# A change to a kernel

A Trainium2 kernel in Tile for eight cores. Each change is traced through the code before it is run; then its result is given, and at the end why.

## The inputs

From the reference program:

~~~python
kernel_name = 'mk_cond_seq_d2_seqx_r2_0f648b'
~~~

The reference program's inputs, by name, type and shape, before any split over the cores:

~~~text
x: bfloat16 [8, 512, 512]
fside_BxS_0: bfloat16 [8, 512]
cond_1024: bfloat16 [8, 512]
L0_cond_Wq: bfloat16 [512, 512]
L0_cond_bq: bfloat16 [512]
L0_cond_Wk: bfloat16 [512, 512]
L0_cond_bk: bfloat16 [512]
L0_cond_Wv: bfloat16 [512, 512]
L0_cond_bv: bfloat16 [512]
L0_cond_W1: bfloat16 [512, 2048]
L0_cond_b1: bfloat16 [2048]
L0_cond_W2: bfloat16 [2048, 512]
L0_cond_b2: bfloat16 [512]
L0_cond_Wc: bfloat16 [1024, 3072]
L0_cond_bc: bfloat16 [3072]
L0_cond_ln1_g: bfloat16 [512]
L0_cond_ln1_b: bfloat16 [512]
L0_cond_ln2_g: bfloat16 [512]
L0_cond_ln2_b: bfloat16 [512]
L1_cond_norm1_g: bfloat16 [512]
L1_cond_norm1_b: bfloat16 [512]
L1_cond_Wq: bfloat16 [512, 512]
L1_cond_Wk: bfloat16 [512, 512]
L1_cond_Wv: bfloat16 [512, 512]
L1_cond_Wo: bfloat16 [512, 512]
L1_cond_norm2_g: bfloat16 [512]
L1_cond_norm2_b: bfloat16 [512]
L1_cond_W1: bfloat16 [512, 2048]
L1_cond_W2: bfloat16 [2048, 512]
L1_cond_ada_W: bfloat16 [512, 3072]
L1_cond_ada_b: bfloat16 [3072]
~~~

## The kernel

This version passes the check below.

~~~python
import numpy as np
import ml_dtypes
from concourse import bass, mybir
AF = mybir.ActivationFunctionType
ALU = mybir.AluOpType
AX = mybir.AxisListType
BF = mybir.dt.bfloat16
F32 = mybir.dt.float32
I32 = mybir.dt.int32
ALL = ("core_a", "core_b", "hbm")
GROUPS = [list(range(8))]
EPS = 1e-5
def input_shard_spec():
    return {
        "x": (ALL, None, None),
        "L0_cond_Wc": (None, ALL),
        "L0_cond_bc": (ALL,),
        "L1_cond_ada_W": (None, ALL),
        "L1_cond_ada_b": (ALL,),
    }
def _constants():
    ident = np.eye(128, dtype=np.float32)
    rot = np.zeros((128, 128), np.float32)
    for h in range(4):
        for j in range(16):
            rot[32 * h + 2 * j + 1, 32 * h + j] = -1.0
            rot[32 * h + 2 * j, 32 * h + 16 + j] = 1.0
    inv = 1.0 / 10000.0 ** (np.arange(0, 32, 2, dtype=np.float32) / 32)
    fr = np.outer(np.arange(512, dtype=np.float32), inv)
    emb = np.concatenate([fr, fr], -1)
    cos = np.tile(np.cos(emb).T, (4, 1))
    sin = np.tile(np.sin(emb).T, (4, 1))
    sel = np.zeros((2, 128, 128), np.float32)
    one = np.zeros((2, 128, 32), np.float32)
    blk = np.zeros((128, 32), np.float32)
    for e in range(2):
        one[e, :, 16 * e:16 * e + 16] = 1.0
        for h in range(4):
            sel[e, 32 * h + 16 * e, 32 * h:32 * h + 32] = 1.0
    for h in range(4):
        blk[32 * h:32 * h + 32, 8 * h:8 * h + 8] = 1.0
    return np.concatenate([ident, rot, cos, sin, sel[0], sel[1], one[0], one[1], blk], 1).astype(ml_dtypes.bfloat16)
def kernel(tc, ins, outs):
    nc = tc.nc
    out = outs[0]
    V, S, G, T = nc.vector, nc.scalar, nc.gpsimd, nc.tensor
    from contextlib import ExitStack
    with ExitStack() as es:
        wp = es.enter_context(tc.sbuf_pool(name="wp", bufs=1))
        ap_ = es.enter_context(tc.sbuf_pool(name="ap", bufs=1))
        rp = es.enter_context(tc.sbuf_pool(name="rp", bufs=2))
        pp = es.enter_context(tc.psum_pool(name="pp", bufs=1))
        ps2 = es.enter_context(tc.psum_pool(name="ps2", bufs=2))
        mmn = [0]
        def mm_tile(dt=F32, shape=(128, 512), n=4):
            mmn[0] += 1
            return pp.tile(list(shape), dt, name=f"mm{mmn[0] % n}")
        cst = wp.tile([128, 1632], BF, name="cst")
        tcr = wp.tile([16, 512], BF, name="tcr")
        wc = wp.tile([128, 8, 384], BF, name="wc")
        ada = wp.tile([128, 4, 384], BF, name="ada")
        xin = wp.tile([128, 4, 512], BF, name="xin")
        b2row = wp.tile([1, 512], BF, name="b2row")
        cdr = nc.inline_tensor(_constants(), name="kconst")
        def wtile(name, kt, n, tag=None):
            return wp.tile([128, kt, n], BF, name=tag or "w_" + name)
        def wload(t, name, eng, step=None):
            kt = t.shape[1]
            src = ins[name][:, :].rearrange("(k p) n -> p k n", p=128)
            step = step or kt
            for a in range(0, kt, step):
                eng.dma_start(t[:, a:a + step, :], src[:, a:a + step, :])
            return t
        wz = ap_.tile([128, 640], BF, name="wz")
        V.memset(wz[:], 0.0)
        wzp = mm_tile()
        for i in range(14):
            T.matmul(wzp[:], wz[:, 0:128], wz[:, 128:640], start=True, stop=True)
        nc.sync.dma_start(tcr[0:8, :], ins["fside_BxS_0"][:, :])
        nc.scalar.dma_start(tcr[8:16, :], ins["cond_1024"][:, :])
        nc.sync.dma_start(cst[:, 0:128], cdr[:, 0:128])
        voff = {}
        def vload(names, nm, eng):
            rows = sum(ins[n].shape[0] // 128 for n in names)
            t = wp.tile([rows, 128], BF, name="vr" + nm)
            r = 0
            for n in names:
                k = ins[n].shape[0] // 128
                voff[n] = (nm, r)
                eng.dma_start(t[r:r + k, :], ins[n][:].rearrange("(k p) -> k p", p=128))
                r += k
            return t
        vra = vload(["L0_cond_bc", "L0_cond_ln1_g", "L0_cond_ln1_b", "L0_cond_bq", "L0_cond_bv"], "a", nc.gpsimd)
        xv = ins["x"][0, :, :].rearrange("(t p) d -> p t d", p=128)
        wcv = ins["L0_cond_Wc"][:, :].rearrange("(k p) n -> p k n", p=128)
        nc.scalar.dma_start(xin[:, 0:2, :], xv[:, 0:2, :])
        wq0 = wload(wtile("L0_cond_Wq", 4, 512), "L0_cond_Wq", nc.sync, 2)
        nc.scalar.dma_start(wc[:, 0:2, :], wcv[:, 0:2, :])
        nc.scalar.dma_start(wc[:, 2:4, :], wcv[:, 2:4, :])
        nc.sync.dma_start(wc[:, 4:6, :], wcv[:, 4:6, :])
        nc.sync.dma_start(wc[:, 6:8, :], wcv[:, 6:8, :])
        wk0 = wload(wtile("L0_cond_Wk", 4, 512), "L0_cond_Wk", nc.sync, 2)
        nc.sync.dma_start(xin[:, 2:4, :], xv[:, 2:4, :])
        wv0 = wload(wtile("L0_cond_Wv", 4, 512), "L0_cond_Wv", nc.sync, 1)
        wload(ada, "L1_cond_ada_W", nc.sync, 1)
        vrb = vload(["L1_cond_ada_b", "L0_cond_ln2_g", "L0_cond_ln2_b", "L1_cond_norm1_g", "L1_cond_norm1_b",
                     "L1_cond_norm2_g", "L1_cond_norm2_b", "L0_cond_b1"], "b", nc.sync)
        nc.sync.dma_start(b2row[:], ins["L0_cond_b2"][:].unsqueeze(0))
        w10 = wload(wtile("L0_cond_W1", 4, 2048), "L0_cond_W1", nc.sync, 1)
        nc.sync.dma_start(cst[:, 128:1632], cdr[:, 128:1632])
        w20 = wload(wtile("L0_cond_W2", 16, 512), "L0_cond_W2", nc.sync, 4)
        wq1 = wload(wtile("L1_cond_Wq", 4, 512, "w_L0_cond_Wq"), "L1_cond_Wq", nc.sync)
        wk1 = wload(wtile("L1_cond_Wk", 4, 512, "w_L0_cond_Wk"), "L1_cond_Wk", nc.sync)
        wv1 = wload(wtile("L1_cond_Wv", 4, 512, "w_L0_cond_Wv"), "L1_cond_Wv", nc.sync)
        wo1 = wload(wtile("L1_cond_Wo", 4, 512, "wc"), "L1_cond_Wo", nc.sync)
        w21 = wload(wtile("L1_cond_W2", 16, 512), "L1_cond_W2", nc.sync, 4)
        w11 = wload(wtile("L1_cond_W1", 4, 2048), "L1_cond_W1", nc.sync, 1)
        ident = cst[:, 0:128]
        rotm = cst[:, 128:256]
        cosT = cst[:, 256:768]
        sinT = cst[:, 768:1280]
        sel = [cst[:, 1280:1408], cst[:, 1408:1536]]
        onesel = [cst[:, 1536:1568], cst[:, 1568:1600]]
        blk = cst[:, 1600:1632]
        ones = ap_.tile([64, 128], BF, name="ones")
        G.memset(ones[:], 1.0)
        tcp = mm_tile(BF, (128, 4, 16))
        for i in range(4):
            T.transpose(tcp[:, i, :], tcr[:, 128 * i:128 * i + 128], ident[0:16, 0:16])
        tcT = ap_.tile([128, 4, 16], BF, name="tcT")
        V.tensor_copy(tcT[:], tcp[:])
        vcols = {}
        def vtrans(vr, nm):
            rows = vr.shape[0]
            vps = mm_tile(BF, (128, rows))
            T.transpose(vps[:], vr[:], ident[0:rows, 0:rows])
            vcols[nm] = ap_.tile([128, rows], F32, name="vcol" + nm)
            V.tensor_copy(vcols[nm][:], vps[:])
        def vc(name, k=4):
            nm, r = voff[name]
            return vcols[nm][:, r:r + k]
        def exchange(cps, bias, l):
            ccm = ap_.tile([128, 8, 3], F32, name=f"ccm{l}")
            V.tensor_tensor(ccm[:], cps[:].rearrange("p n b -> p b n"),
                            bias.unsqueeze(1).to_broadcast([128, 8, 3]), ALU.add)
            cca = ap_.tile([128, 8, 3], F32, name=f"cca{l}")
            with tc.collective(replica_groups=GROUPS, shared_outs=[cca[:]], sems=1) as cc:
                (recv,) = cc.sems
                inc = cc.remote_dma_broadcast_einops(cca[:], ccm[:], remote_sem=recv,
                                                     rearrange="R P S F -> S P R F")
                cc.wait_inc(recv, inc, acquire=[cca[:]])
            return cca
        vtrans(vra, "a")
        cps = mm_tile(F32, (128, 3, 8))
        for n in range(3):
            for k in range(8):
                T.matmul(cps[:, n, :], wc[:, k, 128 * n:128 * n + 128],
                         tcT[:, k % 4, (0 if k < 4 else 8):(8 if k < 4 else 16)],
                         start=k == 0, stop=k == 7)
        cnds = {0: exchange(cps, vc("L0_cond_bc", 3), 0)}
        def chunk(l, i):
            return cnds[l][:].rearrange("p s n -> p (s n)")[:, 4 * i:4 * i + 4]
        def affine(l, gi, bi, gname, bname, nm):
            ab = ap_.tile([128, 2, 4], F32, name="ab_" + nm)
            sc = ap_.tile([128, 4], F32, name="sc_" + nm)
            V.tensor_scalar(sc[:], chunk(l, gi), 1.0, None, ALU.add)
            V.scalar_tensor_tensor(ab[:, 0, :], sc[:], 0.0625, vc(gname), ALU.mult, ALU.mult)
            V.tensor_tensor(ab[:, 1, :], sc[:], vc(bname), ALU.mult)
            V.tensor_tensor(ab[:, 1, :], ab[:, 1, :], chunk(l, bi), ALU.add)
            return ab
        def ln_begin():
            return rp.tile([128, 2, 2, 6], F32, name="st", bufs=3)
        def ln_end(st, nch, xs):
            mv = rp.tile([128, 2, 2], F32, name="mv")
            for t in range(2):
                V.bn_aggr(mv[:, t, :], st[:, t, 0:nch, :].rearrange("p a b -> p (a b)"))
            vh = rp.tile([128, 2], F32, name="vh")
            y = rp.tile([128, 2], F32, name="y")
            t1 = rp.tile([128, 2], F32, name="t1")
            V.tensor_scalar(vh[:], mv[:, :, 1], EPS, None, ALU.add)
            V.tensor_scalar(y[:].bitcast(I32), vh[:].bitcast(I32), -0.5, float(0x5F3759DF), ALU.mult, ALU.add)
            for c in (3.0, 12.0):
                V.tensor_tensor(t1[:], y[:], y[:], ALU.mult)
                V.tensor_tensor(t1[:], t1[:], vh[:], ALU.mult)
                V.scalar_tensor_tensor(y[:], t1[:], c, y[:], ALU.subtract, ALU.mult)
            zs = []
            for t in range(2):
                z = rp.tile([128, 512], BF, name="z", bufs=4)
                V.tensor_scalar(z[:], xs[t], mv[:, t, 0:1], y[:, t:t + 1], ALU.subtract, ALU.mult)
                zs.append(z)
            return zs
        def to_feat(zs, ab, dst, hh, n=4):
            for u in range(2):
                tp = mm_tile(BF, (128, 2, 256), n)
                for t in range(2):
                    for i in range(2):
                        T.transpose(tp[:, i, 128 * t:128 * t + 128],
                                    zs[t][:, 128 * (2 * u + i):128 * (2 * u + i) + 128], ident)
                for i in range(2):
                    f = 2 * u + i
                    d = dst[:, f, 256 * hh:256 * hh + 256]
                    if u == 0 or n < 4:
                        V.tensor_scalar(d, tp[:, i, :], ab[:, 0, f:f + 1], ab[:, 1, f:f + 1], ALU.mult, ALU.add)
                    else:
                        S.activation(d, tp[:, i, :], AF.Identity, bias=ab[:, 1, f:f + 1], scale=ab[:, 0, f:f + 1])
        def bcast(col, nm):
            cb = rp.tile([128, 4], BF, name="cb")
            V.tensor_copy(cb[:], col)
            bp = mm_tile()
            for i in range(4):
                T.matmul(bp[:, 128 * i:128 * i + 128], cb[:, i:i + 1].to_broadcast([128, 128]), ident,
                         start=True, stop=True)
            t = ap_.tile([128, 512], BF, name=nm)
            S.copy(t[:], bp[:])
            return t
        zs0 = []
        for hh in range(2):
            st = ln_begin()
            for t in range(2):
                V.bn_stats(st[:, t, 0, :], xin[:, 2 * hh + t, :])
            zs0.append(ln_end(st, 1, [xin[:, 2 * hh + t, :] for t in range(2)]))
        def wtrans(w, nm):
            wt = ap_.tile([128, 4, 512], BF, name=nm)
            for j in range(4):
                tp = mm_tile(BF, (128, 4, 128))
                for i in range(4):
                    T.transpose(tp[:, i, :], w[:, i, 128 * j:128 * j + 128], ident)
                (V.tensor_copy if j % 2 == 0 else S.copy)(wt[:, j, :], tp[:].rearrange("p a b -> p (a b)"))
            return wt
        wqT = wtrans(wq0, "wqT")
        wkT = wtrans(wk0, "wkT")
        bqc = ap_.tile([128, 4], BF, name="bqc")
        V.tensor_copy(bqc[:], vc("L0_cond_bq"))
        mw = ap_.tile([128, 4, 512], BF, name="mw")
        for i in range(4):
            mp = mm_tile()
            for j in range(4):
                T.matmul(mp[:], wqT[:, j, 128 * i:128 * i + 128], wkT[:, j, :], start=j == 0, stop=j == 3)
            (V.tensor_copy if i % 2 == 0 else S.copy)(mw[:, i, :], mp[:])
        up = mm_tile(F32, (128, 4))
        for i in range(4):
            for j in range(4):
                T.matmul(up[:, i:i + 1], wkT[:, j, 128 * i:128 * i + 128], bqc[:, j:j + 1],
                         start=j == 0, stop=j == 3)
        uc = ap_.tile([128, 4], F32, name="uc")
        sc0 = 1.0 / float(np.sqrt(np.float32(512)))
        V.tensor_scalar(uc[:], up[:], sc0, None, ALU.mult)
        ab1 = affine(0, 1, 2, "L0_cond_ln1_g", "L0_cond_ln1_b", "l0a")
        hT = ap_.tile([128, 4, 512], BF, name="hT")
        for hh in range(2):
            to_feat(zs0[hh], ab1, hT, hh)
        gT = ap_.tile([128, 4, 512], BF, name="gT")
        for i in range(4):
            gp = mm_tile()
            for j in range(4):
                T.matmul(gp[:], mw[:, j, 128 * i:128 * i + 128], hT[:, j, :], start=j == 0, stop=j == 3)
            if i % 2 == 0:
                V.tensor_scalar(gT[:, i, :], gp[:], sc0, uc[:, i:i + 1], ALU.mult, ALU.add)
            else:
                S.activation(gT[:, i, :], gp[:], AF.Identity, bias=uc[:, i:i + 1], scale=sc0)
        a1b = bcast(chunk(0, 0), "a1b")
        abv = rp.tile([128, 4], F32, name="abv")
        V.tensor_tensor(abv[:], chunk(0, 0), vc("L0_cond_bv"), ALU.mult)
        abvb = bcast(abv[:], "abvb")
        xb = [ap_.tile([128, 512], F32, name=f"xb{t}") for t in range(4)]
        for t in range(4):
            G.tensor_tensor(xb[t][:], xin[:, t, :], abvb[:], ALU.add)
        rinv = ap_.tile([128, 4], F32, name="rinv")
        v0 = ap_.tile([128, 4, 512], BF, name="v0")
        prs = []
        def l0_scores(t):
            sp = mm_tile()
            for j in range(4):
                T.matmul(sp[:], gT[:, j, 128 * t:128 * t + 128], hT[:, j, :], start=j == 0, stop=j == 3)
            nm = rp.tile([128, 1], F32, name="nm")
            V.reduce_max(nm[:], sp[:], axis=AX.X, negate=True)
            pr = rp.tile([128, 512], BF, name="pr", bufs=4)
            rs = rp.tile([128, 1], F32, name="rs")
            S.activation(pr[:], sp[:], AF.Exp, bias=nm[:], accum_out=rs[:])
            V.reciprocal(rinv[:, t:t + 1], rs[:])
            prs.append(pr)
        def l0_v(t):
            vp = ps2.tile([128, 512], F32, name="s2")
            for j in range(4):
                T.matmul(vp[:], hT[:, j, 128 * t:128 * t + 128], wv0[:, j, :], start=j == 0, stop=j == 3)
            V.tensor_tensor(v0[:, t, :], vp[:], a1b[:], ALU.mult)
        pTs = []
        def l0_pt(t):
            tp = mm_tile(BF, (128, 4, 128))
            for k in range(4):
                T.transpose(tp[:, k, :], prs[t][:, 128 * k:128 * k + 128], ident)
            pT = ap_.tile([128, 4, 128], BF, name=f"pT{t}")
            S.copy(pT[:], tp[:])
            pTs.append(pT)
        l0_v(0)
        l0_scores(0)
        l0_v(1)
        l0_scores(1)
        l0_v(2)
        l0_scores(2)
        l0_v(3)
        l0_scores(3)
        l0_pt(0)
        l0_pt(1)
        gdum = ap_.tile([128, 1], F32, name="gdum")
        S.activation(gdum[:], prs[3][:, 0:1], AF.Gelu)
        h2T = ap_.tile([128, 4, 512], BF, name="h2T")
        def l0_pv(hh):
            st = ln_begin()
            for t in (2 * hh, 2 * hh + 1):
                op = mm_tile()
                for k in range(4):
                    T.matmul(op[:], pTs[t][:, k, :], v0[:, k, :], start=k == 0, stop=k == 3)
                V.scalar_tensor_tensor(xb[t][:], op[:], rinv[:, t:t + 1], xb[t][:], ALU.mult, ALU.add)
                V.bn_stats(st[:, t % 2, 0, :], xb[t][:])
            return ln_end(st, 1, [xb[2 * hh + t][:] for t in range(2)])
        vtrans(vrb, "b")
        ab2 = affine(0, 4, 5, "L0_cond_ln2_g", "L0_cond_ln2_b", "l0b")
        zsa = l0_pv(0)
        l0_pt(2)
        l0_pt(3)
        to_feat(zsa, ab2, h2T, 0)
        zsb = l0_pv(1)
        a2b = bcast(chunk(0, 3), "a2b")
        to_feat(zsb, ab2, h2T, 1)
        th = ap_.tile([128, 4, 8], F32, name="th")
        S.activation(th[:], tcT[:, :, 8:16], AF.Tanh, scale=0.5)
        V.tensor_scalar(th[:], th[:], 0.5, 0.5, ALU.mult, ALU.add)
        sil = ap_.tile([128, 4, 8], BF, name="sil")
        V.tensor_tensor(sil[:], th[:], tcT[:, :, 8:16], ALU.mult)
        cps1 = mm_tile(F32, (128, 3, 8))
        for n in range(3):
            for k in range(4):
                T.matmul(cps1[:, n, :], ada[:, k, 128 * n:128 * n + 128], sil[:, k, :],
                         start=k == 0, stop=k == 3)
        cnds[1] = exchange(cps1, vc("L1_cond_ada_b", 3), 1)
        h1T = ap_.tile([128, 16, 512], BF, name="h1T")
        nb1, b1o = voff["L0_cond_b1"]
        def mlp1(w, src, hh, bias):
            for f4 in range(4):
                fp = ps2.tile([128, 4, 256], F32, name="s2")
                for q in range(4):
                    f = 4 * f4 + q
                    for j in range(4):
                        T.matmul(fp[:, q, :], w[:, j, 128 * f:128 * f + 128], src[:, j, 256 * hh:256 * hh + 256],
                                 start=j == 0, stop=j == 3)
                    if bias:
                        S.activation(h1T[:, f, 256 * hh:256 * hh + 256], fp[:, q, :], AF.Gelu,
                                     bias=vcols[nb1][:, b1o + f:b1o + f + 1])
                if not bias:
                    S.activation(h1T[:, 4 * f4:4 * f4 + 4, 256 * hh:256 * hh + 256], fp[:], AF.Gelu)
        mlp1(w10, h2T, 0, True)
        mlp1(w10, h2T, 1, True)
        ab3 = affine(1, 1, 0, "L1_cond_norm1_g", "L1_cond_norm1_b", "l1a")
        ab4 = affine(1, 4, 3, "L1_cond_norm2_g", "L1_cond_norm2_b", "l1b")
        gm1 = bcast(chunk(1, 2), "gm1")
        gm2 = bcast(chunk(1, 5), "gm2")
        for k in range(4):
            G.tensor_tensor(wo1[:, k, :], wo1[:, k, :], gm1[:], ALU.mult)
        for k in range(16):
            G.tensor_tensor(w21[:, k, :], w21[:, k, :], gm2[:], ALU.mult)
        xnT = ap_.tile([128, 4, 512], BF, name="wqT")
        edum = ap_.tile([128, 1], F32, name="edum")
        v1 = ap_.tile([128, 4, 512], BF, name="wkT")
        attT = ap_.tile([128, 4, 512], BF, name="mw")
        qrT = ap_.tile([128, 4, 512], BF, name="hT")
        krT = ap_.tile([128, 4, 512], BF, name="gT")
        safe = ap_.tile([128, 6], F32, name="safe")
        sc1 = float(32 ** -0.5)
        LIM = 80.0 / sc1
        A, B, ALLC = slice(0, 256), slice(256, 512), slice(0, 512)
        def l0_mlp2(hh):
            st = ln_begin()
            for t in (2 * hh, 2 * hh + 1):
                op = mm_tile()
                T.matmul(op[:], ones[0:1, :], b2row[:], start=True, stop=False)
                for f in range(16):
                    T.matmul(op[:], h1T[:, f, 128 * t:128 * t + 128], w20[:, f, :], start=False, stop=f == 15)
                gb = rp.tile([128, 512], BF, name="gb")
                for c in range(2):
                    cs = slice(256 * c, 256 * c + 256)
                    S.activation(gb[:, cs], op[:, cs], AF.Gelu)
                    V.tensor_tensor(gb[:, cs], gb[:, cs], a2b[:, cs], ALU.mult)
                    V.tensor_tensor(xb[t][:, cs], gb[:, cs], xb[t][:, cs], ALU.add)
                    V.bn_stats(st[:, t % 2, c, :], xb[t][:, cs])
            if hh == 1:
                S.activation(edum[:], gb[:, 511:512], AF.Exp, scale=0.0)
            return ln_end(st, 2, [xb[2 * hh + t][:] for t in range(2)])
        NB = [4]
        def proj(w, g, cs, eng, dst=None):
            n = cs.stop - cs.start
            qp = mm_tile(F32, (128, n), NB[0])
            for j in range(4):
                T.matmul(qp[:], w[:, j, 128 * g:128 * g + 128], xnT[:, j, cs], start=j == 0, stop=j == 3)
            qb = dst
            if qb is None:
                qb = rp.tile([128, n], BF, name="qb", bufs=5)
                o = qb[:]
            else:
                o = qb[:, cs]
            (S.copy if eng is S else V.tensor_copy)(o, qp[:])
            return qb
        def rope(qb, dst, cs, fast):
            n = cs.stop - cs.start
            rpp = mm_tile(F32, (128, n), NB[0])
            T.matmul(rpp[:], rotm, qb[:], start=True, stop=True)
            ta = rp.tile([128, n], BF, name="ta", bufs=3)
            tb = rp.tile([128, n], BF, name="tb", bufs=3)
            E = V if fast else G
            V.tensor_tensor(tb[:], rpp[:], sinT[:, cs], ALU.mult)
            V.tensor_tensor(ta[:], qb[:], cosT[:, cs], ALU.mult)
            E.tensor_tensor(dst[:, cs], ta[:], tb[:], ALU.add)
            sq = rp.tile([128, n], BF, name="sq", bufs=3)
            if fast:
                S.activation(sq[:], dst[:, cs], AF.Square)
            else:
                G.tensor_tensor(sq[:], dst[:, cs], dst[:, cs], ALU.mult)
            return sq
        fls = {}
        def check(key, sqs, prior, col):
            n = sqs[0].shape[1]
            m = 32 * len(sqs)
            nq = mm_tile(F32, (128, n), NB[0])
            for e, sq in enumerate(sqs):
                T.matmul(nq[32 * e:32 * e + 32, :], blk, sq[:], start=True, stop=True, tile_position=(0, 32 * e))
            mx = rp.tile([m, 1], F32, name=f"mx{m}")
            V.reduce_max(mx[:], nq[0:m, :], axis=AX.X)
            fl = rp.tile([m, 1], BF, name=f"fl{key}", bufs=1)
            V.tensor_scalar(fl[:], mx[:], LIM, None, ALU.is_gt)
            fls[key] = fl
            seq = [fls[p] for p in prior] + [fl]
            for i, f in enumerate(seq):
                T.matmul(nq[:, 0:1], ones[0:f.shape[0], :], f[:], start=i == 0, stop=i == len(seq) - 1)
            V.tensor_scalar(safe[:, col:col + 1], nq[:, 0:1], 0.5, sc1, ALU.is_lt, ALU.mult)
        def vproj(t):
            vp = ps2.tile([128, 512], F32, name="s2")
            for j in range(4):
                T.matmul(vp[:], xnT[:, j, 128 * t:128 * t + 128], wv1[:, j, :], start=j == 0, stop=j == 3)
            S.copy(v1[:, t, :], vp[:])
        class St:
            pass
        H = [St(), St()]
        for h_ in H:
            h_.ps = {}
        last = St()
        def scores(hh, g, kp):
            qs = B if hh else A
            scol = {(0, 0, 0): 4, (1, 0, 0): 5, (1, 0, 1): 5}.get((hh, g, kp), g)
            pes = []
            for pr in range(2):
                sp = ps2.tile([128, 2, 2, 256], F32, name="s2")
                for kk in range(2):
                    k = 2 * kp + kk
                    for hl in range(2):
                        h = 2 * pr + hl
                        T.matmul(sp[:, hl, kk, :], krT[32 * h:32 * h + 32, g, 128 * k:128 * k + 128],
                                 qrT[32 * h:32 * h + 32, g, qs], start=True, stop=True)
                pe = rp.tile([128, 2, 2, 256], BF, name="pe", bufs=6)
                S.activation(pe[:], sp[:], AF.Exp, scale=safe[:, scol:scol + 1])
                pes.append(pe)
            last.pe = pes[1]
            return pes
        def pvsum(hh, g, kp, pes):
            e = g % 2
            hf = H[hh]
            if kp == 0:
                hf.pv = pp.tile([128, 256], F32, name="mm2")
                if e == 0:
                    hf.sm = pp.tile([128, 256], F32, name="mm3")
            for kk in range(2):
                k = 2 * kp + kk
                for h in range(4):
                    T.matmul(hf.pv[32 * h:32 * h + 32, :], v1[:, k, 128 * g + 32 * h:128 * g + 32 * h + 32],
                             pes[h // 2][:, h % 2, kk, :], start=k == 0, stop=k == 3, tile_position=(0, 32 * h))
                for h in range(4):
                    T.matmul(hf.sm[32 * h:32 * h + 32, :], onesel[e], pes[h // 2][:, h % 2, kk, :],
                             start=k == 0 and e == 0, stop=k == 3 and e == 1, tile_position=(0, 32 * h))
            if kp == 1:
                pvs = rp.tile([128, 256], F32, name="pvs", bufs=4)
                V.tensor_copy(pvs[:], hf.pv[:])
                hf.ps[g] = pvs
                if e == 1:
                    hf.sms = rp.tile([128, 256], F32, name="sms")
                    V.tensor_copy(hf.sms[:], hf.sm[:])
        def normalise(hh, p):
            hf = H[hh]
            qs = B if hh else A
            rib = rp.tile([128, 256], BF, name="rib")
            with nc.allow_low_precision(reason="softmax normaliser feeds a bf16 product"):
                V.reciprocal(rib[:], hf.sms[:])
            for gg in (2 * p, 2 * p + 1):
                bc = mm_tile(F32, (128, 256), 2)
                T.matmul(bc[:], sel[gg % 2], rib[:], start=True, stop=True)
                V.tensor_tensor(attT[:, gg, qs], hf.ps[gg][:], bc[:], ALU.mult)
        def wo(st, t, n):
            op = mm_tile(n=n)
            for g in range(4):
                T.matmul(op[:], attT[:, g, 128 * t:128 * t + 128], wo1[:, g, :], start=g == 0, stop=g == 3)
            for c in range(2):
                cs = slice(256 * c, 256 * c + 256)
                V.tensor_tensor(xb[t][:, cs], op[:, cs], xb[t][:, cs], ALU.add)
                V.bn_stats(st[:, t % 2, c, :], xb[t][:, cs])
        zs = l0_mlp2(0)
        to_feat(zs, ab3, xnT, 0)
        zs = l0_mlp2(1)
        qa, ka = proj(wq1, 0, A, S), proj(wk1, 0, A, S)
        vproj(0)
        sqa = [rope(qa, qrT[:, 0, :], A, True), rope(ka, krT[:, 0, :], A, True)]
        vproj(1)
        qkb = {1: [rp.tile([128, 512], BF, name="qb", bufs=5) for _ in range(2)]}
        proj(wq1, 1, A, S, qkb[1][0])
        proj(wk1, 1, A, S, qkb[1][1])
        check("a", sqa, [], 4)
        to_feat(zs, ab3, xnT, 1)
        P = {}
        P[0] = scores(0, 0, 0)
        sqk = rope(proj(wk1, 0, B, V), krT[:, 0, :], B, True)
        check("b", [sqk], ["a"], 0)
        P[1] = scores(0, 0, 1)
        proj(wq1, 1, B, V, qkb[1][0])
        proj(wk1, 1, B, V, qkb[1][1])
        vproj(2)
        vproj(3)
        NB[0] = 2
        def p12(g):
            qkb[g] = (proj(wq1, g, ALLC, S), proj(wk1, g, ALLC, V))
        def p34(g):
            qb, kb = qkb[g]
            qkb[g] = [rope(qb, qrT[:, g, :], ALLC, False), rope(kb, krT[:, g, :], ALLC, False)]
        def p5(g):
            check(g, qkb[g], [], g)
        def q0b():
            check("c", [rope(proj(wq1, 0, B, V), qrT[:, 0, :], B, False)], ["a", "b"], 5)
        p34(1)
        units = [(hh, g, kp) for hh in range(2) for g in range(4) for kp in range(2)]
        pre = wp.tile([128, 16, 256], BF, name="w_L0_cond_W2")
        lnA = St()
        def mlp1a(f2):
            fp = mm_tile(F32, (128, 2, 256), 2)
            for q in range(2):
                f = 2 * f2 + q
                for j in range(4):
                    T.matmul(fp[:, q, :], w11[:, j, 128 * f:128 * f + 128], h2T[:, j, 0:256],
                             start=j == 0, stop=j == 3)
            V.tensor_copy(pre[:, 2 * f2:2 * f2 + 2, :], fp[:])
        def lnstart():
            lnA.st = ln_begin()
            wo(lnA.st, 0, 2)
        def lnmid():
            wo(lnA.st, 1, 2)
            lnA.zs = ln_end(lnA.st, 2, [xb[0][:], xb[1][:]])
        fill = {
            (0, 0, 0): [lambda: p12(2)],
            (0, 0, 1): [lambda: p34(2)],
            (0, 1, 0): [lambda: p12(3)],
            (0, 1, 1): [lambda: p34(3)],
            (0, 2, 0): [lambda: normalise(0, 0)],
            (0, 2, 1): [q0b],
            (1, 0, 0): [lambda: normalise(0, 1)],
            (1, 0, 1): [lnstart],
            (1, 1, 0): [lnmid],
            (1, 2, 0): [lambda: to_feat(lnA.zs, ab4, h2T, 0, 2), lambda: normalise(1, 0), lambda: mlp1a(0)],
            (1, 2, 1): [lambda: mlp1a(1), lambda: mlp1a(2)],
            (1, 3, 0): [lambda: mlp1a(3), lambda: mlp1a(4)],
            (1, 3, 1): [lambda: mlp1a(5), lambda: mlp1a(6), lambda: mlp1a(7)],
        }
        for i, u in enumerate(units):
            if 0 < i < len(units) - 1:
                if units[i + 1][0] == 0 and units[i + 1][2] == 0:
                    p5(units[i + 1][1])
                P[i + 1] = scores(*units[i + 1])
            pvsum(*u, P.pop(i))
            for f in fill.get(u, []):
                f()
        one1 = ap_.tile([128, 1], F32, name="one1")
        S.activation(one1[:], last.pe[:, 1, 1, 255:256], AF.Identity, scale=0.0, bias=1.0)
        for f4 in range(4):
            S.activation(h1T[:, 4 * f4:4 * f4 + 4, 0:256], pre[:, 4 * f4:4 * f4 + 4, :], AF.Gelu, scale=one1[:])
        normalise(1, 1)
        st = ln_begin()
        wo(st, 2, 4)
        wo(st, 3, 4)
        zs = ln_end(st, 2, [xb[2][:], xb[3][:]])
        def mlp2(hh):
            evs = wp.tile([128, 2, 8, 512], BF, name=("w_L0_cond_W1", "w_L0_cond_W2")[hh])
            for t in (2 * hh, 2 * hh + 1):
                op = mm_tile()
                for f in range(16):
                    T.matmul(op[:], h1T[:, f, 128 * t:128 * t + 128], w21[:, f, :], start=f == 0, stop=f == 15)
                mine = ap_.tile([128, 512], BF, name=f"mine{t}")
                V.tensor_tensor(mine[:], op[:], xb[t][:], ALU.add)
                every = evs[:, t % 2, :, :]
                with tc.collective(replica_groups=GROUPS, shared_outs=[every], sems=1) as cc:
                    (recv,) = cc.sems
                    inc = cc.remote_dma_broadcast_einops(every, mine[:], remote_sem=recv,
                                                         repeat="R p f -> S p R f")
                    cc.wait_inc(recv, inc, acquire=[every])
                nc.sync.dma_start(out[:, 128 * t:128 * t + 128, :].rearrange("r p f -> p r f"), every)
        mlp2(0)
        to_feat(zs, ab4, h2T, 1)
        mlp1(w11, h2T, 1, False)
        mlp2(1)
~~~

## The check

Each version is built for the chip and then run in the instruction-level simulator with its race detector on. The run must end, and the outputs must be finite and agree with the reference within bounds. A version can fail by a data race, a semaphore race, a deadlock, NaN or inf, wrong values, a read of memory that it has not written, or a refusal by the build. The simulator fills memory that was never written with NaN and refuses most reads of bytes that still belong to an earlier tile. Tile gives a tile its slot at its first write; tiles of one tag take their slots in the order in which the code first writes them, while other ready work may be reordered; a deadlock over slots is found when the kernel is built. The race detector takes semaphore waits and drains, with what follows from them, as order. Queue order serves between TensorE's matmuls and transposes, except in the row-tile case below; on another engine it does not order a compute instruction's write after an earlier compute instruction's read, whatever the distance. It also counts as data races, when nothing orders them, two engines on one PSUM bank and 32-partition quadrant, reads included; two matmuls from different row tiles of one tiling mode into one bank and quadrant; and two Pool instructions in which different Q7 cores both read or both write the same 16 partitions, the cores being counted from each operand's start partition. A wait on an engine's compute instruction covers its earlier compute instructions. Most reads of SBUF or PSUM bytes last written under another tensor's name are refused, padding included.

## Change 1, to the kernel above

~~~diff
--- before.py
+++ after.py
@@ -365,9 +365,9 @@
         attT = ap_.tile([128, 4, 512], BF, name="mw")
         qrT = ap_.tile([128, 4, 512], BF, name="hT")
         krT = ap_.tile([128, 4, 512], BF, name="gT")
-        safe = ap_.tile([128, 6], F32, name="safe")
+        safe = ap_.tile([128, 9], F32, name="safe")
         sc1 = float(32 ** -0.5)
-        LIM = 80.0 / sc1
+        LIM = 40.0 / sc1
         A, B, ALLC = slice(0, 256), slice(256, 512), slice(0, 512)
         def l0_mlp2(hh):
             st = ln_begin()
@@ -400,37 +400,44 @@
                 o = qb[:, cs]
             (S.copy if eng is S else V.tensor_copy)(o, qp[:])
             return qb
-        def rope(qb, dst, cs, fast):
+        def rot(qb, dst, cs, eng):
             n = cs.stop - cs.start
             rpp = mm_tile(F32, (128, n), NB[0])
             T.matmul(rpp[:], rotm, qb[:], start=True, stop=True)
             ta = rp.tile([128, n], BF, name="ta", bufs=3)
             tb = rp.tile([128, n], BF, name="tb", bufs=3)
-            E = V if fast else G
+            V.tensor_tensor(ta[:], qb[:], cosT[:, cs], ALU.mult)
             V.tensor_tensor(tb[:], rpp[:], sinT[:, cs], ALU.mult)
-            V.tensor_tensor(ta[:], qb[:], cosT[:, cs], ALU.mult)
-            E.tensor_tensor(dst[:, cs], ta[:], tb[:], ALU.add)
-            sq = rp.tile([128, n], BF, name="sq", bufs=3)
-            if fast:
-                S.activation(sq[:], dst[:, cs], AF.Square)
+            eng.tensor_tensor(dst[:, cs], ta[:], tb[:], ALU.add)
+        def square(qb, eng):
+            sq = rp.tile([128, qb.shape[1]], BF, name="sq", bufs=3)
+            if eng is S:
+                S.activation(sq[:], qb[:], AF.Square)
             else:
-                G.tensor_tensor(sq[:], dst[:, cs], dst[:, cs], ALU.mult)
+                eng.tensor_tensor(sq[:], qb[:], qb[:], ALU.mult)
             return sq
+        nqs = {}
         fls = {}
-        def check(key, sqs, prior, col):
-            n = sqs[0].shape[1]
+        def norms(key, sqs):
+            n = max(sq.shape[1] for sq in sqs)
             m = 32 * len(sqs)
             nq = mm_tile(F32, (128, n), NB[0])
             for e, sq in enumerate(sqs):
-                T.matmul(nq[32 * e:32 * e + 32, :], blk, sq[:], start=True, stop=True, tile_position=(0, 32 * e))
+                w = sq.shape[1]
+                for c in range(0, n, w):
+                    T.matmul(nq[32 * e:32 * e + 32, c:c + w], blk, sq[:], start=True, stop=True,
+                             tile_position=(0, 32 * e))
             mx = rp.tile([m, 1], F32, name=f"mx{m}")
             V.reduce_max(mx[:], nq[0:m, :], axis=AX.X)
             fl = rp.tile([m, 1], BF, name=f"fl{key}", bufs=1)
             V.tensor_scalar(fl[:], mx[:], LIM, None, ALU.is_gt)
             fls[key] = fl
-            seq = [fls[p] for p in prior] + [fl]
-            for i, f in enumerate(seq):
-                T.matmul(nq[:, 0:1], ones[0:f.shape[0], :], f[:], start=i == 0, stop=i == len(seq) - 1)
+            nqs[key] = nq
+        def guard(key, keys, col):
+            nq = nqs[key]
+            for i, k in enumerate(keys):
+                f = fls[k]
+                T.matmul(nq[:, 0:1], ones[0:f.shape[0], :], f[:], start=i == 0, stop=i == len(keys) - 1)
             V.tensor_scalar(safe[:, col:col + 1], nq[:, 0:1], 0.5, sc1, ALU.is_lt, ALU.mult)
         def vproj(t):
             vp = ps2.tile([128, 512], F32, name="s2")
@@ -445,7 +452,7 @@
         last = St()
         def scores(hh, g, kp):
             qs = B if hh else A
-            scol = {(0, 0, 0): 4, (1, 0, 0): 5, (1, 0, 1): 5}.get((hh, g, kp), g)
+            scol = 8 if (hh, g, kp) == (0, 0, 0) else 4 * hh + g
             pes = []
             for pr in range(2):
                 sp = ps2.tile([128, 2, 2, 256], F32, name="s2")
@@ -503,36 +510,65 @@
         zs = l0_mlp2(0)
         to_feat(zs, ab3, xnT, 0)
         zs = l0_mlp2(1)
+        def qtile(n=512):
+            return rp.tile([128, n], BF, name=f"qb{n}", bufs=3)
+        kb, qb = {}, {}
         qa, ka = proj(wq1, 0, A, S), proj(wk1, 0, A, S)
+        sqa = [square(qa, S), square(ka, S)]
         vproj(0)
-        sqa = [rope(qa, qrT[:, 0, :], A, True), rope(ka, krT[:, 0, :], A, True)]
+        rot(qa, qrT[:, 0, :], A, V)
+        rot(ka, krT[:, 0, :], A, V)
         vproj(1)
-        qkb = {1: [rp.tile([128, 512], BF, name="qb", bufs=5) for _ in range(2)]}
-        proj(wq1, 1, A, S, qkb[1][0])
-        proj(wk1, 1, A, S, qkb[1][1])
-        check("a", sqa, [], 4)
+        kb[1] = qtile()
+        qb[1] = proj(wq1, 1, A, S)
+        proj(wk1, 1, A, S, kb[1])
+        norms("a", sqa)
+        guard("a", ["a"], 8)
         to_feat(zs, ab3, xnT, 1)
         P = {}
-        P[0] = scores(0, 0, 0)
-        sqk = rope(proj(wk1, 0, B, V), krT[:, 0, :], B, True)
-        check("b", [sqk], ["a"], 0)
-        P[1] = scores(0, 0, 1)
-        proj(wq1, 1, B, V, qkb[1][0])
-        proj(wk1, 1, B, V, qkb[1][1])
+        sqs = {}
+        def SC(hh, g, kp):
+            P[hh, g, kp] = scores(hh, g, kp)
+        def PV(hh, g, kp):
+            pvsum(hh, g, kp, P.pop((hh, g, kp)))
+        def pKQ(g):
+            kb[g] = proj(wk1, g, ALLC, V, qtile())
+            qb[g] = proj(wq1, g, A, S)
+        def sqKQ(g, eng):
+            sqs[g] = [square(kb[g], eng), square(qb[g], eng)]
+        def rKQ(g):
+            rot(kb[g], krT[:, g, :], ALLC, G)
+            rot(qb[g], qrT[:, g, :], A, G)
+        def nKQ(g):
+            norms(f"k{g}", sqs[g])
+        def gKQ(g):
+            guard(f"k{g}", [f"k{g}"], g)
+        def pQB(g):
+            qb[g] = proj(wq1, g, B, V)
+            sqs[g] = [square(qb[g], G)]
+        def rQB(g):
+            rot(qb[g], qrT[:, g, :], B, G)
+        def nQB(g):
+            norms(f"q{g}", sqs[g])
+        def gQB(g):
+            guard(f"q{g}", [f"q{g}"] + ([f"k{g}"] if g else ["a", "b"]), 4 + g)
+        SC(0, 0, 0)
+        kb0 = proj(wk1, 0, B, V)
+        sqb = [square(kb0, S)]
+        proj(wk1, 1, B, S, kb[1])
+        rot(kb0, krT[:, 0, :], B, V)
         vproj(2)
+        norms("b", sqb)
+        SC(0, 0, 1)
+        guard("b", ["a", "b"], 0)
+        sqKQ(1, S)
+        rKQ(1)
+        NB[0] = 2
         vproj(3)
-        NB[0] = 2
-        def p12(g):
-            qkb[g] = (proj(wq1, g, ALLC, S), proj(wk1, g, ALLC, V))
-        def p34(g):
-            qb, kb = qkb[g]
-            qkb[g] = [rope(qb, qrT[:, g, :], ALLC, False), rope(kb, krT[:, g, :], ALLC, False)]
-        def p5(g):
-            check(g, qkb[g], [], g)
-        def q0b():
-            check("c", [rope(proj(wq1, 0, B, V), qrT[:, 0, :], B, False)], ["a", "b"], 5)
-        p34(1)
-        units = [(hh, g, kp) for hh in range(2) for g in range(4) for kp in range(2)]
+        nKQ(1)
+        pKQ(2)
+        sqKQ(2, G)
+        gKQ(1)
         pre = wp.tile([128, 16, 256], BF, name="w_L0_cond_W2")
         lnA = St()
         def mlp1a(f2):
@@ -543,35 +579,80 @@
                     T.matmul(fp[:, q, :], w11[:, j, 128 * f:128 * f + 128], h2T[:, j, 0:256],
                              start=j == 0, stop=j == 3)
             V.tensor_copy(pre[:, 2 * f2:2 * f2 + 2, :], fp[:])
-        def lnstart():
-            lnA.st = ln_begin()
-            wo(lnA.st, 0, 2)
-        def lnmid():
-            wo(lnA.st, 1, 2)
-            lnA.zs = ln_end(lnA.st, 2, [xb[0][:], xb[1][:]])
-        fill = {
-            (0, 0, 0): [lambda: p12(2)],
-            (0, 0, 1): [lambda: p34(2)],
-            (0, 1, 0): [lambda: p12(3)],
-            (0, 1, 1): [lambda: p34(3)],
-            (0, 2, 0): [lambda: normalise(0, 0)],
-            (0, 2, 1): [q0b],
-            (1, 0, 0): [lambda: normalise(0, 1)],
-            (1, 0, 1): [lnstart],
-            (1, 1, 0): [lnmid],
-            (1, 2, 0): [lambda: to_feat(lnA.zs, ab4, h2T, 0, 2), lambda: normalise(1, 0), lambda: mlp1a(0)],
-            (1, 2, 1): [lambda: mlp1a(1), lambda: mlp1a(2)],
-            (1, 3, 0): [lambda: mlp1a(3), lambda: mlp1a(4)],
-            (1, 3, 1): [lambda: mlp1a(5), lambda: mlp1a(6), lambda: mlp1a(7)],
-        }
-        for i, u in enumerate(units):
-            if 0 < i < len(units) - 1:
-                if units[i + 1][0] == 0 and units[i + 1][2] == 0:
-                    p5(units[i + 1][1])
-                P[i + 1] = scores(*units[i + 1])
-            pvsum(*u, P.pop(i))
-            for f in fill.get(u, []):
-                f()
+        def W(t):
+            if t == 0:
+                lnA.st = ln_begin()
+            wo(lnA.st, t, 2)
+            if t == 1:
+                lnA.zs = ln_end(lnA.st, 2, [xb[0][:], xb[1][:]])
+        PV(0, 0, 0)
+        rKQ(2)
+        SC(0, 1, 0)
+        PV(0, 0, 1)
+        nKQ(2)
+        SC(0, 1, 1)
+        pKQ(3)
+        sqKQ(3, G)
+        PV(0, 1, 0)
+        gKQ(2)
+        SC(0, 2, 0)
+        rKQ(3)
+        PV(0, 1, 1)
+        nKQ(3)
+        SC(0, 2, 1)
+        normalise(0, 0)
+        PV(0, 2, 0)
+        gKQ(3)
+        pQB(0)
+        SC(0, 3, 0)
+        PV(0, 2, 1)
+        rQB(0)
+        pQB(1)
+        SC(0, 3, 1)
+        nQB(0)
+        PV(0, 3, 0)
+        rQB(1)
+        gQB(0)
+        SC(1, 0, 0)
+        nQB(1)
+        PV(0, 3, 1)
+        pQB(2)
+        SC(1, 0, 1)
+        normalise(0, 1)
+        gQB(1)
+        PV(1, 0, 0)
+        W(0)
+        SC(1, 1, 0)
+        PV(1, 0, 1)
+        W(1)
+        rQB(2)
+        SC(1, 1, 1)
+        nQB(2)
+        PV(1, 1, 0)
+        pQB(3)
+        gQB(2)
+        SC(1, 2, 0)
+        PV(1, 1, 1)
+        rQB(3)
+        to_feat(lnA.zs, ab4, h2T, 0, 2)
+        nQB(3)
+        SC(1, 2, 1)
+        gQB(3)
+        mlp1a(0)
+        PV(1, 2, 0)
+        SC(1, 3, 0)
+        normalise(1, 0)
+        mlp1a(1)
+        PV(1, 2, 1)
+        mlp1a(2)
+        SC(1, 3, 1)
+        mlp1a(3)
+        PV(1, 3, 0)
+        mlp1a(4)
+        mlp1a(5)
+        PV(1, 3, 1)
+        mlp1a(6)
+        mlp1a(7)
         one1 = ap_.tile([128, 1], F32, name="one1")
         S.activation(one1[:], last.pe[:, 1, 1, 255:256], AF.Identity, scale=0.0, bias=1.0)
         for f4 in range(4):
~~~

### Trace

1. The diff, hunk by hunk.
- `safe` grows from 6 to 9 fp32 columns; `LIM` becomes `40.0 / sc1`.
- `rope` becomes `rot` (writes `qrT`/`krT`) and `square` (tag `sq`, 3 slots). `check` becomes `norms` (PSUM tile `nq`, tags `mx`, `fl`) and `guard` (ones-matmuls into `nq[:, 0:1]`, then one `safe` column).
- `scores` picks `scol = 8` for unit (0,0,0), else `4 * hh + g`.
- The prologue and the unit loop are replaced by explicit calls: new tag `qb512` (3 slots), dictionaries `kb`, `qb`, `sqs`, `nqs`, `P`, and wrappers `SC`, `PV`, `pKQ`, `nKQ`, `gKQ`, `pQB`, `gQB`, `W`.

2. `LIM` and the norms. `square` now takes the projection before rotation. Rotation mixes each pair orthogonally inside a 32-row head, so the head's sum of squares is kept up to bf16 rounding. Halving `LIM` makes `fl` stricter and stays a guard on magnitude. Nothing wrong follows for ordinary projections.

3. `rot`. `ta` and `tb` are written by VectorE; `eng` is V or G for the add. The Pool form reads SBUF tiles and writes SBUF only; `rpp` is read by V. Legal. For `rot(qb[g], qrT[:, g, :], A, G)` the tile `qb[g]` has 256 columns, matching `cs`; for `kb[g]` it has 512 with `ALLC`. Shapes close.

4. `square`. `sqKQ(1, S)` reads all 512 columns of `kb[1]`. Who wrote them? `proj(wk1, 1, A, S, kb[1])` wrote 0:256 and `proj(wk1, 1, B, S, kb[1])` wrote 256:512, both earlier in the code. `sqKQ(2, G)` reads tiles filled by `pKQ(2)` just before. Closed.

5. `sq` slots, 3. Sequence: two in `sqa`, one in `sqb`, two for g=1, two for g=2, and so on. The fourth needs the first of `sqa`, released by `norms("a", sqa)`. The g=2 pair needs `sqb` and one of the g=1 pair; their readers `norms("b")` and `nKQ(1)` precede. At the end, `pQB(3)` follows `nQB(2)`. No cycle.

6. `norms` with mixed widths. For `sqs[1]` the widths are 512 and 256, n=512, m=64. For e=0: w=512, c=0 only. For e=1: w=256, c=0 and 256. Rows 0:64 and columns 0:512 are all written before `V.reduce_max(mx[:], nq[0:m, :], ...)`. The second start=True clears only the has_written bits of its bank and quadrant, not data, as the Trainium skill's PSUM page states, and nothing accumulates there. Closed.

7. `nq` lives from `norms` to `guard`, with other `mm0`/`mm1` tiles between. Is there a slot cycle? After `nKQ(1)`, `pKQ(2)` first writes two `mm` tiles; one of them shares the tag of `nq` and waits for its release, which comes after `gKQ(1)`. `gKQ(1)` needs only `flk1`, `ones` and `nq`, none of which comes from `pKQ(2)`. It can be scheduled ahead. The same holds for `nKQ(2)`, with `pKQ(3)` and `PV(0,1,0)` between, and for `nQB(1)`, with `pQB(2)` and `normalise(0, 1)` between. No dependency returns to the blocked tile.

8. `pe` slots, 6, two per `SC`. First trip: SC(0,0,0) and SC(0,0,1) take four; PV(0,0,0) comes before SC(0,1,0), which takes slots 5 and 6; PV(0,0,1) precedes SC(0,1,1). Middle: SC(1,0,1) precedes PV(1,0,0) with two units open. Last: SC(1,3,1) with (1,3,0) open. At most two or three units are live. `mm2` and `mm3` keep the earlier `PV` order. Closed.

9. Which `safe` column does each `SC` read, and is it written earlier in the code? `scores` runs `S.activation(pe[:], sp[:], AF.Exp, scale=safe[:, scol:scol + 1])`.
- SC(0,0,0): column 8, written by `guard("a", ["a"], 8)`, earlier. Closed.
- SC(0,0,1): `4 * 0 + 0` = column 0. Its only writer is `guard("b", ["a", "b"], 0)`. The printed order is `norms("b", sqb)`, `SC(0, 0, 1)`, `guard("b", ["a", "b"], 0)`. The reader is first.
- SC(0,1,*): column 1 from `gKQ(1)`, earlier. SC(0,2,*): column 2 after `gKQ(2)`. SC(0,3,*): column 3 after `gKQ(3)`.
- SC(1,0,*): column 4 after `gQB(0)`; SC(1,1,*): column 5 after `gQB(1)`; SC(1,2,*): column 6 after `gQB(2)`; SC(1,3,*): column 7 after `gQB(3)`.

10. Following column 0. Could another line have filled it? `safe` is a fresh tile with its own tag in a one-buffer pool; there is no memset, and the only write before this point goes to column 8. In the earlier kernel `check("b", [sqk], ["a"], 0)` stood before `P[1] = scores(0, 0, 1)`; that order is now reversed. Could the scheduler rescue it by running the guard first? Dependencies are recorded in code order, so the guard's write is a write after the read and must wait for the two exponentials. On every schedule, then, ScalarE takes its per-partition scale from four bytes per partition that nothing has written. The scale multiplies the scores before Exp, so the NaN there would make both `pe` tiles of (0,0,1) NaN, then `hf.pv` and `hf.sm`.

11. Remaining places. `qb` now holds only 256-column tiles: 5 × 512 B, plus `qb512` 3 × 1024 B, is 5632 B against 5120 B; growth is small. `kb[1]`, `kb[2]`, `kb[3]` take three slots with no reuse. `W(0)` follows `normalise(0, 1)`, and `normalise(1, 0)` follows PV(1,1,1). `mlp1a(0)` follows `to_feat(lnA.zs, ab4, h2T, 0, 2)`. These close.

12. Weighing. The slot order and the norms hold on paper. The read of `safe[:, 0:1]` in SC(0,0,1) ahead of its only writer is certain on every schedule and comes early in the attention part. NaN downstream is its consequence, so E is the near alternative label; the first fault is the read of never-written memory. The forecast is a failure by that read.

Verdict before the run: it reads memory that it has not written, or goes out of bounds (chance of passing: 4 in 100).

### Result

The version read memory that it had not written, or went out of bounds.

~~~text
concourse.bass_interp.WorkerFailure: Worker process crashed during simulation: 1 (exit code 1), 2 (exit code 1), 3 (exit code 1), 4 (exit code 1), 5 (exit code 1), 6 (exit code 1), 7 (exit code 1), 8 (exit code 1)
Worker 1 raised RuntimeError: Attempt to read data for sbuf tensor safe_937 (id: 121) accessed memory that's uninitialized
(The other workers' errors are in this exception's `raised`, and on stderr.)
~~~

## Trying a fix

Steps 9 and 10 of the trace found this. `safe_937` in worker 1's message is the `safe` tile, and the other seven workers crashed too. The likely bytes are column 0, read by `SC(0, 0, 1)` ahead of `guard("b", ["a", "b"], 0)`; swapping the two lines supplies that order.

~~~diff
--- before.py
+++ after.py
@@ -560,6 +560,6 @@
         vproj(2)
         norms("b", sqb)
+        guard("b", ["a", "b"], 0)
         SC(0, 0, 1)
-        guard("b", ["a", "b"], 0)
         sqKQ(1, S)
         rKQ(1)
~~~

Column 0 now has its writer before its reader; columns 1 to 8 already had theirs. The guard needs only `fla`, `flb`, `ones` and the tile of `norms("b", sqb)`, so no slot cycle appears, and no space is added. The later order of projections, rotations and scores closes on recount. What remains is a fault that the crash hid, such as a head norm above the halved `LIM`, which would zero a scale. Chance of passing: 88 in 100.

The patched version passed the check.

The run confirms that with the guard first the kernel builds, ends and agrees with the reference; it was not run on a chip. The swap cures the fault and adds no more order than the data need. It gives up only the change's placing of that guard behind `SC(0, 0, 1)`. The code shows no other column that is read before its write. The forecast's worry, a head norm above `LIM`, did not make this run fail.

## Why change 1 failed

The stated check decides the case: most reads of memory that was never written are refused, this one of an activation's scale included, and Tile keeps a later write behind an earlier read. Before the change these lines were protected by `check("b", [sqk], ["a"], 0)`, which computed the flag and wrote the column in one call ahead of `P[1] = scores(0, 0, 1)`. Splitting it into `norms` and `guard` let the score call slip in front of the write.

On a chip the results could be wrong: the code makes whatever bytes lie there the scale of an Exp. This was not run on a chip.

The trace in hindsight. Steps 9 and 10 decided it, with the column table and the write-after-read order.

Step 11 is right in "5632 B against 5120 B". In the earlier kernel the `qb` tag was sized to its largest tile, 512 bf16 columns or 1024 B, with 5 slots: 5120 B. The changed code has `qb` 5 × 512 = 2560 B plus `qb512` 3 × 1024 = 3072 B, which is 5632 B. `qtile()` is called three times, so "take three slots with no reuse" stands too.

Step 2 is false in "Rotation mixes each pair orthogonally" and in the sum of squares that it says is kept. In `_constants` the matrix `rot` moves -q[2j+1] to row j and q[2j] to row 16+j of a head, while `emb` gives rows j and 16+j the same angle. Row j becomes q[j]·cos - q[2j+1]·sin, which is not the rotation of one pair. The sum of squares can therefore change, but apart from rounding it at most doubles, since each new square is at most the old square plus the square of the moved value. The halved `LIM` covers that factor of two, so the step's conclusion stands.

The patched version settles the doubts in steps 5, 7 and 8 about slot cycles: it keeps those orders and passed.

To carry over. When a schedule of guard and score calls is rewritten by hand, list for each score call the `safe` column that it reads and check that the guard writing that column stands earlier in the code, since Tile will order a later write after the read. The same holds for any part of a tile: since most reads of memory that was never written are refused, the line that first writes it should stand before the lines that read it.
